# A change to a kernel

A Trainium2 kernel in Tile for eight cores. Each change is traced through the code before it is run; then its result is given, and at the end why.

## The inputs

From the reference program:

~~~python
kernel_name = 'mk_vit_tower_postln_d1_tok_img768_r4_9994be'
~~~

The reference program's inputs, by name, type and shape, before any split over the cores:

~~~text
x: bfloat16 [64, 3, 128, 128]
L0_tok_patch_w: bfloat16 [192, 3, 16, 16]
L0_tok_patch_b: bfloat16 [192]
L0_tok_ln_g: bfloat16 [192]
L0_tok_ln_b: bfloat16 [192]
L0_tok_qkv_w: bfloat16 [192, 576]
L0_tok_qkv_b: bfloat16 [576]
L0_tok_proj_w: bfloat16 [192, 192]
L0_tok_proj_b: bfloat16 [192]
L0_tok_ff1_w: bfloat16 [192, 768]
L0_tok_ff1_b: bfloat16 [768]
L0_tok_ff2_w: bfloat16 [768, 192]
L0_tok_ff2_b: bfloat16 [192]
L0_attn_W_qkv: bfloat16 [192, 576]
L0_attn_b_qkv: bfloat16 [576]
L0_attn_W_proj: bfloat16 [192, 192]
L0_attn_b_proj: bfloat16 [192]
L0_attn_W_gp: bfloat16 [192, 49]
L0_attn_alpha: bfloat16 [1]
L0_ffn_gate_w: bfloat16 [16, 192]
L0_ffn_w1: bfloat16 [16, 512, 192]
L0_ffn_w2: bfloat16 [16, 192, 512]
L0_ffn_w3: bfloat16 [16, 512, 192]
L0_ffn_sw1: bfloat16 [1024, 192]
L0_ffn_sw2: bfloat16 [192, 1024]
L0_ffn_sw3: bfloat16 [1024, 192]
~~~

## The kernel

This version passes the check below.

~~~python
from contextlib import ExitStack
import ml_dtypes
import numpy as np
import concourse.bass as bass
from concourse import mybir
BF = mybir.dt.bfloat16
F16 = mybir.dt.float16
F32 = mybir.dt.float32
I32 = mybir.dt.int32
U32 = mybir.dt.uint32
ALU = mybir.AluOpType
ACT = mybir.ActivationFunctionType
AX = mybir.AxisListType
PE_ENG = mybir.EngineType.PE
SP_ENG = mybir.EngineType.SP
DVE_ENG = mybir.EngineType.DVE
ALL = ("core_a", "core_b", "hbm")
NE = 16
NOV = 15
NSLOT = 2048
ROW = 256
def input_shard_spec():
    return {
        "x": (ALL, None, None, None),
        "L0_ffn_w1": (ALL, None, None),
        "L0_ffn_w2": (ALL, None, None),
        "L0_ffn_w3": (ALL, None, None),
        "L0_ffn_sw1": (ALL, None),
        "L0_ffn_sw2": (None, ALL),
        "L0_ffn_sw3": (ALL, None),
    }
def _pe_table():
    n, d = 64, 192
    pos = np.arange(n, dtype=np.float32)[:, None]
    i = np.arange(d // 2, dtype=np.float32)[None, :]
    ang = pos / np.power(np.float32(10000.0), np.float32(2.0) * i / np.float32(d))
    pe = np.zeros((n, d), np.float32)
    pe[:, 0::2] = np.sin(ang)
    pe[:, 1::2] = np.cos(ang)
    return np.concatenate([pe, pe], 0)
def _consts():
    c = np.zeros((128, 128 * 4 + 6), np.float32)
    c[:, :128] = np.eye(128)
    blk = np.full((128, 128), -1e30, np.float32)
    blk[:64, :64] = 0
    blk[64:, 64:] = 0
    c[:, 128:256] = blk
    c[:, 256:384] = np.triu(np.ones((128, 128)), 1)
    c[:, 384:512] = 1.0
    for h in range(6):
        c[16 * h : 16 * h + 16, 512 + h] = 1.0
    return c.astype(ml_dtypes.bfloat16)
F_PE, F_THR, F_64E, F_CB, F_TOK, F_ONE, F_IB, F_I16, F_MH, F_EPS, F_HM = 0, 192, 199, 215, 231, 235, 252, 492, 508, 510, 511
F_N = 517
def _fconsts():
    c = np.zeros((128, F_N), np.float32)
    c[:, F_PE : F_PE + 192] = _pe_table()
    c[:, F_THR : F_THR + 7] = 64.0 * np.arange(1, 8)
    c[:, F_64E : F_64E + 16] = 64.0 * np.arange(16)
    c[:, F_CB : F_CB + 16] = 960.0 - 64.0 * np.arange(16)
    c[:, F_TOK : F_TOK + 4] = np.arange(4)[None] * 128 + np.arange(128)[:, None]
    c[:, F_ONE : F_ONE + 17] = 1.0
    c[:, F_IB : F_IB + 240] = np.repeat(np.arange(15), 16)[None]
    c[:, F_I16 : F_I16 + 16] = np.arange(16)[None]
    c[:, F_MH : F_MH + 2] = 0.5
    c[:, F_EPS] = 1e-5
    for h in range(6):
        c[16 * h : 16 * h + 16, F_HM + h] = 1.0
    return c
def kernel(tc, ins, outs):
    nc = tc.nc
    out = outs[0]
    x_in = ins["x"]
    g = lambda n: ins["L0_" + n][:]
    V, S, P, T = nc.vector, nc.scalar, nc.gpsimd, nc.tensor
    c_dram = nc.inline_tensor(_consts(), name="k_consts")
    f_dram = nc.inline_tensor(_fconsts(), name="k_fconsts")
    R4 = range(4)
    R2 = range(2)
    TS = [slice(t * 128, (t + 1) * 128) for t in R4]
    HS = [slice(h * 256, (h + 1) * 256) for h in R2]
    with ExitStack() as es:
        cst = es.enter_context(tc.sbuf_pool(name="cst", bufs=1))
        wk = es.enter_context(tc.sbuf_pool(name="wk", bufs=4))
        w3 = es.enter_context(tc.sbuf_pool(name="w3", bufs=3))
        sm = es.enter_context(tc.sbuf_pool(name="sm", bufs=4))
        L = es.enter_context(tc.sbuf_pool(name="L", bufs=1))
        dram = es.enter_context(tc.tile_pool(name="dr", bufs=1, space=bass.MemoryType.DRAM))
        ptr = es.enter_context(tc.psum_pool(name="ptr", bufs=2))
        pmm = es.enter_context(tc.psum_pool(name="pmm", bufs=6))
        def tr_ps():
            return ptr.tile([128, 1024], BF, name="trps", tag="trps")
        def mm_ps():
            return pmm.tile([128, 512], F32, name="mmps", tag="mmps")
        def act_set(name):
            tc.keep_in_program_order(S.preload_act_table_set(name))
        NLEXP = "natural_log_exp_and_others"
        GELU = "gelu_apprx_tanh_and_others"
        SILU = "silu_and_others"
        xin = L.tile([128, 3, 1024], BF, name="xin", tag="A")
        def load_x(b, eng):
            eng.dma_start(out=xin[16 * b : 16 * b + 16], in_=x_in[b].rearrange("c (hp pp) q -> hp c (pp q)", pp=8))
        cs = cst.tile([128, 518], BF, name="cs")
        pw = L.tile([96, 2, 768], BF, name="pw", tag="pw")
        fc = cst.tile([128, F_N], F32, name="fc")
        load_x(0, nc.sync)
        load_x(6, nc.gpsimd)
        load_x(1, nc.scalar)
        load_x(2, nc.sync)
        load_x(7, nc.gpsimd)
        load_x(3, nc.scalar)
        load_x(4, nc.sync)
        load_x(5, nc.scalar)
        nc.sync.dma_start(out=pw[:], in_=g("tok_patch_w").rearrange("(s d) c p q -> d s (c p q)", s=2))
        nc.scalar.dma_start(out=cs[:], in_=c_dram[:, :])
        ident, blkmask, tri, ones = (cs[:, i * 128 : (i + 1) * 128] for i in range(4))
        id96 = ident[0:96, 0:96]
        w13n = L.tile([128, 2, 2, 4, 192], BF, name="w13n", tag="nat")
        w2n = L.tile([96, 2, 2, 512], BF, name="w2n", tag="Z")
        xa = L.tile([128, 2816], BF, name="xa", tag="r2")
        xb_ = L.tile([128, 2816], BF, name="xb_", tag="r3")
        s1n, s3n = xa[:, 2048:2240], xa[:, 2240:2432]
        s2n = xa[0:96, 2432:2688].rearrange("p (s i) -> p s i", s=2)
        nc.sync.dma_start(out=w13n[:, 0], in_=g("ffn_w1").rearrange("e (p k) d -> p e (k d)", p=128))
        nc.sync.dma_start(out=w13n[:, 1], in_=g("ffn_w3").rearrange("e (p k) d -> p e (k d)", p=128))
        nc.sync.dma_start(out=s1n, in_=g("ffn_sw1")[:, :])
        nc.sync.dma_start(out=s3n, in_=g("ffn_sw3")[:, :])
        nc.sync.dma_start(out=s2n, in_=g("ffn_sw2").rearrange("(s d) i -> d s i", s=2))
        nc.sync.dma_start(out=fc[:], in_=f_dram[:, :])
        nc.sync.dma_start(out=w2n[:], in_=g("ffn_w2").rearrange("e (s d) i -> d e s i", s=2))
        wA = L.tile([96, 2, 1408], BF, name="wA", tag="r0")
        wB = L.tile([96, 2, 1408], BF, name="wB", tag="r1")
        f1w, qkvw = wA[:, :, 0:768], wA[:, :, 768:1344]
        aqkvw, apw, pjw, gpw = wB[:, :, 0:576], wB[:, :, 576:768], wB[:, :, 768:960], wB[:, :, 960:1009]
        f2w = cst.tile([128, 6, 192], BF, name="f2w")
        gwn = cst.tile([16, 192], BF, name="gwn")
        nc.sync.dma_start(out=f1w, in_=g("tok_ff1_w").rearrange("(s d) f -> d s f", s=2))
        nc.sync.dma_start(out=f2w[:], in_=g("tok_ff2_w").rearrange("(p k) d -> p k d", p=128))
        nc.sync.dma_start(out=qkvw, in_=g("tok_qkv_w").rearrange("(s d) f -> d s f", s=2))
        nc.sync.dma_start(out=pjw, in_=g("tok_proj_w").rearrange("(s d) f -> d s f", s=2))
        nc.sync.dma_start(out=aqkvw, in_=g("attn_W_qkv").rearrange("(s d) f -> d s f", s=2))
        nc.sync.dma_start(out=apw, in_=g("attn_W_proj").rearrange("(s d) f -> d s f", s=2))
        nc.sync.dma_start(out=gpw, in_=g("attn_W_gp").rearrange("(s d) f -> d s f", s=2))
        nc.sync.dma_start(out=gwn[:], in_=g("ffn_gate_w")[:, :])
        def bcast(name, ap, n=192):
            t = cst.tile([128, n], BF, name=name)
            nc.gpsimd.dma_start(out=t[:], in_=ap.partition_broadcast(128))
            return t
        def colvec(name, ap, p, k, pat="(k p) -> p k"):
            t = cst.tile([p, k], BF, name=name)
            with nc.allow_non_contiguous_dma(reason="small bias"):
                nc.gpsimd.dma_start(out=t[:], in_=ap.rearrange(pat, p=p))
            return t
        pb_bc = bcast("pb_bc", g("tok_patch_b"))
        lg_bc = bcast("lg_bc", g("tok_ln_g"))
        lb_bc = bcast("lb_bc", g("tok_ln_b"))
        alpha = cst.tile([128, 1], BF, name="alpha")
        nc.gpsimd.dma_start(out=alpha[:], in_=g("attn_alpha").partition_broadcast(128))
        f1b = colvec("f1b", g("tok_ff1_b"), 128, 6, "(p k) -> p k")
        f2b = colvec("f2b", g("tok_ff2_b"), 96, 2)
        qkvb = colvec("qkvb", g("tok_qkv_b"), 96, 6)
        pjb = colvec("pjb", g("tok_proj_b"), 96, 2)
        aqkvb = colvec("aqkvb", g("attn_b_qkv"), 96, 6)
        apb_bc = bcast("apb_bc", g("attn_b_proj"))
        peb = cst.tile([128, 192], F32, name="peb")
        P.tensor_tensor(out=peb[:], in0=fc[:, F_PE : F_PE + 192], in1=lb_bc[:], op=ALU.add)
        io512 = cst.tile([128, 512], F16, name="io512")
        P.iota(out=io512[:], pattern=[[1, 4], [4, 128]], base=0, channel_multiplier=0, allow_small_or_imprecise_dtypes=True)
        gwt = [cst.tile([128, 128], BF, name=f"gwp{i}") for i in R4]
        for t in R4:
            P.memset(gwt[t][:], 0.0)
        xslot = dram.tile([NSLOT, ROW // 2], F32, name="xslot")
        zrow = cst.tile([128, ROW // 2], F32, name="zrow")
        P.memset(zrow[:], 0.0)
        P.memset(zrow[:, 96:97], -1.0)
        xsv = xslot[:, :].rearrange("(j p) c -> p j c", p=128)
        act_set(NLEXP)
        eps = fc[:, F_EPS : F_EPS + 1]
        def rstd(rs, var):
            S.activation(out=rs, in_=var, func=ACT.Ln, bias=eps)
            S.activation(out=rs, in_=rs, func=ACT.Exp, scale=-0.5)
        pwT = L.tile([128, 6, 192], BF, name="pwT", tag="pwT")
        xr = L.tile([128, 3, 8, 8, 16], BF, name="xr", tag="B")
        xT = [xa[:, 0:1024], xa[:, 1024:2048], xb_[:, 0:1024]]
        xT = [a.rearrange("p (h n w) -> p h n w", h=2, w=8) for a in xT]
        for j0 in range(0, 6, 3):
            ps = pmm.tile([128, 1024], BF, name="pps", tag="mmps")
            for j in range(3):
                for s in range(2):
                    T.transpose(out=ps[:, j * 192 + s * 96 : j * 192 + s * 96 + 96],
                                in_=pw[:, s, (j0 + j) * 128 : (j0 + j + 1) * 128], identity=id96)
            V.tensor_copy(out=pwT[:, j0 : j0 + 3, :], in_=ps[:, 0:576].rearrange("p (j d) -> p j d", j=3))
        for c in range(3):
            xs_ = xin[:, c].rearrange("p (pp w q) -> p w pp q", pp=8, w=8)
            V.tensor_copy(out=xr[:, c, 0:5], in_=xs_[:, 0:5])
            S.copy(out=xr[:, c, 5:8], in_=xs_[:, 5:8])
            for hw, en in ((0, V), (1, S)):
                ps = tr_ps() if hw == 0 else pmm.tile([128, 1024], BF, name="xps", tag="mmps")
                for w in range(4):
                    T.transpose(out=ps[:, w * 128 : (w + 1) * 128], in_=xr[:, c, hw * 4 + w].rearrange("p a b -> p (a b)"), identity=ident)
                o = xT[c][:, :, :, hw * 4 : hw * 4 + 4]
                i = ps[:, 0:512].rearrange("p (w bh ph) -> p ph bh w", w=4, ph=2)
                if hw == 0:
                    V.tensor_copy(out=o, in_=i)
                else:
                    S.copy(out=o, in_=i)
        x0T = L.tile([96, 2, 512], BF, name="x0T", tag="X")
        def to_T(dst, src_bf, t, on_act=False):
            ps = tr_ps()
            for s in range(2):
                T.transpose(out=ps[0:96, s * 128 : (s + 1) * 128], in_=src_bf[:, s * 96 : (s + 1) * 96], identity=ident)
            o, i = dst[:, :, TS[t]], ps[0:96, 0:256].rearrange("p (s n) -> p s n", s=2)
            if on_act:
                S.copy(out=o, in_=i)
            else:
                V.tensor_copy(out=o, in_=i)
        def stats(srcs, rs):
            mv = sm.tile([128, 2, 2], F32, name="mv")
            sts = []
            for a in srcs:
                sts.append(sm.tile([128, 6], F32, name="st"))
                V.bn_stats(out=sts[-1][:], in_=a)
            for i, st in enumerate(sts):
                V.bn_aggr(out=mv[:, i], in_=st[:])
            rstd(rs[:], mv[:, :, 1])
            return mv
        ea = cst.tile([128, 1], F32, name="ea")
        sa = cst.tile([128, 2], F32, name="sa")
        sq = cst.tile([128, 2], F32, name="sq")
        for h in R2:
            pss = []
            for t in (2 * h, 2 * h + 1):
                ps = mm_ps()
                pss.append(ps)
                T.matmul(ps[:, 0:192], lhsT=ident, rhs=pb_bc[:], start=True, stop=False)
                for j in range(6):
                    c, ph = divmod(j, 2)
                    T.matmul(ps[:, 0:192], lhsT=xT[c][:, ph].rearrange("p n w -> p (n w)")[:, TS[t]],
                             rhs=pwT[:, j, :], start=False, stop=j == 5)
            rs = sm.tile([128, 2], F32, name="rs")
            mv = stats([p[:, 0:192] for p in pss], rs)
            if h == 0:
                tc.keep_in_program_order(S.activation(out=ea[:], in_=alpha[:], func=ACT.Exp, scale=-1.0))
            else:
                act_set(GELU)
            for i in R2:
                t = 2 * h + i
                xe = w3.tile([128, 192], F32, name="xe", tag="sub")
                x0b = wk.tile([128, 192], BF, name="x0b", tag="b192")
                V.scalar_tensor_tensor(out=xe[:], in0=pss[i][:, 0:192], scalar=mv[:, i, 0:1], in1=lg_bc[:], op0=ALU.subtract, op1=ALU.mult)
                V.scalar_tensor_tensor(out=x0b[:], in0=xe[:], scalar=rs[:, i : i + 1], in1=peb[:], op0=ALU.mult, op1=ALU.add)
                to_T(x0T, x0b[:], t, on_act=True)
        w13loc = L.tile([128, 2, 2, 768], BF, name="w13loc", tag="xsT")
        w2loc = L.tile([128, 2, 4, 192], BF, name="w2loc")
        wsl = L.tile([128, 704], BF, name="wsl", tag="pwT")
        ws13loc, ws2loc = wsl[0:96, 0:512], wsl[:, 512:704]
        def moe_shared():
            ps = tr_ps()
            for s in range(2):
                for m, wn in enumerate((s1n, s3n)):
                    T.transpose(out=ps[0:96, (s * 2 + m) * 128 : (s * 2 + m + 1) * 128], in_=wn[:, s * 96 : (s + 1) * 96], identity=ident)
                T.transpose(out=ps[:, 512 + s * 96 : 512 + s * 96 + 96], in_=s2n[:, s, :], identity=id96)
            V.tensor_copy(out=ws13loc, in_=ps[0:96, 0:512])
            V.tensor_copy(out=ws2loc, in_=ps[:, 512:704])
        def moe_weights(e):
            for m in range(2):
                ps = tr_ps()
                for k in range(4):
                    T.transpose(out=ps[:, k * 128 : (k + 1) * 128], in_=w13n[:, m, e, k, 0:128], identity=ident)
                for k in range(4):
                    T.transpose(out=ps[k % 2 * 64 : k % 2 * 64 + 64, 512 + k // 2 * 128 : 640 + k // 2 * 128], in_=w13n[:, m, e, k, 128:192], identity=ident)
                V.tensor_copy(out=w13loc[:, e, m], in_=ps[:, 0:768])
            ps = tr_ps()
            for k in range(4):
                for s in range(2):
                    T.transpose(out=ps[:, k * 192 + s * 96 : k * 192 + s * 96 + 96],
                                in_=w2n[:, e, s, k:512:4], identity=id96)
            V.tensor_copy(out=w2loc[:, e], in_=ps[:, 0:768].rearrange("p (k d) -> p k d", k=4))
        w13 = cst.tile([128, 8, 3072], BF, name="w13")
        w2 = cst.tile([128, 8, 1536], BF, name="w2")
        ws13 = cst.tile([96, 8, 512], BF, name="ws13")
        ws2 = cst.tile([128, 8, 192], BF, name="ws2")
        grp = [list(range(8))]
        def moe_broadcast(e):
            pairs = [(w13[:, :, e * 1536 : (e + 1) * 1536], w13loc[:, e].rearrange("p m i -> p (m i)")),
                     (w2[:, :, e * 768 : (e + 1) * 768], w2loc[:, e].rearrange("p k d -> p (k d)"))]
            if e == 0:
                pairs = [(ws13[:], ws13loc), (ws2[:], ws2loc)] + pairs
            with tc.collective(replica_groups=grp, shared_outs=[a for a, _ in pairs], sems=len(pairs)) as cc:
                for (dst, src), sem in zip(pairs, cc.sems):
                    cc.remote_dma_broadcast_einops(dst, src, remote_sem=sem, repeat="R p f -> S p R f")
                for (dst, src), sem in zip(pairs, cc.sems):
                    cc.wait_inc(sem, 16, acquire=[dst])
        w13f = w13[:].rearrange("p r f -> p (r f)")
        w2f = w2[:].rearrange("p r f -> p (r f)")
        hT = L.tile([128, 6, 512], BF, name="hT", tag="A")
        def ff1(srcT, h):
            for m in range(6):
                ps = mm_ps()
                for s in range(2):
                    T.matmul(ps[:, 0:256], lhsT=f1w[:, s, m:768:6], rhs=srcT[:, s, HS[h]], start=s == 0, stop=s == 1)
                S.activation(out=hT[:, m, HS[h]], in_=ps[:, 0:256], func=ACT.Gelu_apprx_tanh, bias=f1b[:, m : m + 1])
        def evacT(dst, pss, bias, h, eng="VS"):
            for s in R2:
                if eng[s] == "V":
                    V.tensor_scalar(out=dst[:, s, HS[h]], in0=pss[s][0:96, 0:256], scalar1=bias[:, s : s + 1], scalar2=None, op0=ALU.add)
                else:
                    S.activation(out=dst[:, s, HS[h]], in_=pss[s][0:96, 0:256], func=ACT.Identity, bias=bias[:, s : s + 1])
        def ff2(dst, h, res=None, eng="VS"):
            pss = [mm_ps() for s in R2]
            for s in range(2):
                o = pss[s][0:96, 0:256]
                if res is not None:
                    T.matmul(o, lhsT=id96, rhs=res[:, s, HS[h]], start=True, stop=False)
                for m in range(6):
                    T.matmul(o, lhsT=f2w[:, m, s * 96 : (s + 1) * 96], rhs=hT[:, m, HS[h]], start=m == 0 and res is None, stop=m == 5)
            evacT(dst, pss, f2b, h, eng)
        ff1(x0T, 0)
        ff1(x0T, 1)
        moe_shared()
        moe_weights(0)
        moe_broadcast(0)
        act_set(NLEXP)
        yo = L.tile([96, 2, 2, 512], BF, name="yo", tag="r3")
        y1T, oT = yo[:, 0], yo[:, 1]
        for h in R2:
            ff2(y1T, h)
        pjbv = cst.tile([96, 2], F32, name="pjbv")
        ps = mm_ps()
        for s in range(2):
            for k in range(2):
                T.matmul(ps[0:96, s : s + 1], lhsT=pjw[:, k, s * 96 : (s + 1) * 96], rhs=qkvb[:, 4 + k : 5 + k], start=k == 0, stop=k == 1)
        V.tensor_tensor(out=pjbv[:], in0=ps[0:96, 0:2], in1=pjb[:], op=ALU.add)
        V.tensor_scalar_add(out=ea[:], in0=ea[:], scalar1=1.0)
        V.reciprocal(out=sa[:, 0:1], in_=ea[:])
        V.tensor_scalar(out=sa[:, 1:2], in0=sa[:, 0:1], scalar1=-1.0, scalar2=1.0, op0=ALU.mult, op1=ALU.add)
        P.tensor_tensor(out=sq[:], in0=sa[:], in1=fc[:, F_MH : F_MH + 2], op=ALU.pow)
        for t in R4:
            P.tensor_copy(out=gwt[t][:, 49:50], in_=sq[:, 0:1])
        wvT = cst.tile([96, 2, 192], BF, name="wvT")
        wvp = cst.tile([96, 2, 192], BF, name="wvp")
        bvp = cst.tile([128, 192], F32, name="bvp")
        pt = tr_ps()
        for k in range(2):
            for s in range(2):
                T.transpose(out=pt[0:96, s * 192 + k * 96 : s * 192 + k * 96 + 96], in_=aqkvw[:, k, 384 + s * 96 : 480 + s * 96], identity=id96)
        V.tensor_copy(out=wvT[:], in_=pt[0:96, 0:384].rearrange("p (s d) -> p s d", s=2))
        ps = mm_ps()
        for k in range(2):
            for s in range(2):
                T.matmul(ps[0:96, k * 192 : (k + 1) * 192], lhsT=wvT[:, s, k * 96 : (k + 1) * 96], rhs=apw[:, s, :], start=s == 0, stop=s == 1)
        V.tensor_copy(out=wvp[:], in_=ps[0:96, 0:384].rearrange("p (k d) -> p k d", k=2))
        ps = mm_ps()
        for s in range(2):
            T.matmul(ps[:, 0:192], lhsT=aqkvb[:, 4 + s : 5 + s].to_broadcast([96, 128]), rhs=apw[:, s, :], start=s == 0, stop=s == 1)
        V.tensor_copy(out=bvp[:], in_=ps[:, 0:192])
        gT = cst.tile([96, 2, 16], BF, name="gT")
        pt = tr_ps()
        for s in range(2):
            T.transpose(out=pt[0:96, s * 16 : (s + 1) * 16], in_=gwn[:, s * 96 : (s + 1) * 96], identity=ident[0:16, 0:16])
        V.tensor_copy(out=gT[:], in_=pt[0:96, 0:32].rearrange("p (s e) -> p s e", s=2))
        qk = L.tile([96, 2, 2, 512], BF, name="qk", tag="r2")
        qT, kT = qk[:, 0], qk[:, 1]
        kblk = L.tile([96, 2, 6, 512], BF, name="kblk", tag="B")
        vblk = L.tile([128, 8, 6, 2, 17], BF, name="vblk", tag="pw")
        P.memset(vblk[:], 0.0)
        P.memset(vblk[0:64, :, :, 0, 16:17], 1.0)
        P.memset(vblk[64:128, :, :, 1, 16:17], 1.0)
        KENG = "VVVVPS"
        def qkp(h):
            for s in range(2):
                pk, pq = mm_ps(), mm_ps()
                for k in range(2):
                    T.matmul(pk[0:96, 0:256], lhsT=qkvw[:, k, 192 + s * 96 : 288 + s * 96], rhs=y1T[:, k, HS[h]], start=k == 0, stop=k == 1)
                if h == 0:
                    V.tensor_scalar(out=kT[:, s, HS[h]], in0=pk[0:96, 0:256], scalar1=qkvb[:, 2 + s : 3 + s], scalar2=None, op0=ALU.add)
                else:
                    S.activation(out=kT[:, s, HS[h]], in_=pk[0:96, 0:256], func=ACT.Identity, bias=qkvb[:, 2 + s : 3 + s])
                for k in range(2):
                    T.matmul(pq[0:96, 0:256], lhsT=qkvw[:, k, s * 96 : s * 96 + 96], rhs=y1T[:, k, HS[h]], start=k == 0, stop=k == 1)
                S.activation(out=qT[:, s, HS[h]], in_=pq[0:96, 0:256], func=ACT.Identity, bias=qkvb[:, s : s + 1])
        def kbl(h):
            for s in range(2):
                for c, en in enumerate(KENG):
                    o, i, m = kblk[:, s, c, HS[h]], kT[:, s, HS[h]], fc[0:96, F_HM + c : F_HM + c + 1]
                    if en == "S":
                        S.activation(out=o, in_=i, func=ACT.Copy, scale=m)
                    else:
                        (V if en == "V" else P).tensor_scalar(out=o, in0=i, scalar1=m, scalar2=None, op0=ALU.mult)
        e_bf = [wk.tile([128, 12, 64], BF, name="e_bf") for t in R4]
        def scores(t):
            for s in R2:
                ps = mm_ps()
                for i in range(2):
                    b = 2 * t + i
                    T.matmul(ps[i * 64 : i * 64 + 64, 0:384], lhsT=qT[:, s, b * 64 : (b + 1) * 64], rhs=kblk[:, s, :, b * 64 : (b + 1) * 64], start=True, stop=True)
                mx = sm.tile([128, 6], F32, name="mx")
                sv = ps[:, 0:384].rearrange("p (h k) -> p h k", h=6)
                V.reduce_max(out=mx[:], in_=sv, axis=AX.X)
                sub = w3.tile([128, 6, 64], F32, name="sub")
                V.tensor_tensor(out=sub[:], in0=sv, in1=mx[:].unsqueeze(2).to_broadcast([128, 6, 64]), op=ALU.subtract)
                S.activation(out=e_bf[t][:, s * 6 : (s + 1) * 6, :], in_=sub[:], func=ACT.Exp, scale=0.25)
        def vproj(bp):
            ps = mm_ps()
            for hp in range(2):
                for i in range(2):
                    b = bp * 2 + i
                    for k in range(2):
                        T.matmul(ps[hp * 64 : hp * 64 + 64, i * 96 : (i + 1) * 96], lhsT=y1T[:, k, b * 64 : (b + 1) * 64],
                                 rhs=qkvw[:, k, 384:576].rearrange("p (h two d) -> p h two d", two=2, d=16)[:, :, hp, :], start=k == 0, stop=k == 1)
            for hp in range(2):
                sl = slice(hp * 64, hp * 64 + 64)
                S.copy(out=vblk[sl, bp * 2 : bp * 2 + 2, :, hp, 0:16], in_=ps[sl, 0:192].rearrange("p (i h d) -> p i h d", i=2, d=16))
        pT, obs = {}, {}
        def avT(t):
            ps = tr_ps()
            for hp in range(6):
                T.transpose(out=ps[:, hp * 128 : (hp + 1) * 128], in_=e_bf[t][:, 2 * hp : 2 * hp + 2, :].rearrange("p a k -> p (a k)"), identity=ident)
            pT[t] = w3.tile([128, 6, 128], BF, name="pT")
            S.copy(out=pT[t][:], in_=ps[:, 0:768].rearrange("p (h q) -> p h q", h=6))
        def avM(t):
            po = mm_ps()
            for i in range(2):
                for hp in range(6):
                    T.matmul(po[i * 64 : i * 64 + 64, hp * 34 : (hp + 1) * 34], lhsT=pT[t][:, hp, i * 64 : (i + 1) * 64],
                             rhs=vblk[:, 2 * t + i, hp, :, :].rearrange("p a d -> p (a d)"), start=True, stop=True)
            pov = po[:, 0:204].rearrange("p (h d) -> p h d", d=17)
            ri = sm.tile([128, 12, 1], F32, name="ri")
            V.reciprocal(out=ri[:], in_=pov[:, :, 16:17])
            obs[t] = wk.tile([128, 192], BF, name="ob", tag="b192")
            V.tensor_tensor(out=obs[t][:].rearrange("p (h d) -> p h d", d=16), in0=pov[:, :, 0:16], in1=ri[:].to_broadcast([128, 12, 16]), op=ALU.mult)
        def avO(t):
            to_T(oT, obs[t][:], t, on_act=t < 2)
        x1T = L.tile([96, 2, 512], BF, name="x1T", tag="X1")
        def proj(h, eng):
            pss = [mm_ps() for s in R2]
            for s in range(2):
                o = pss[s][0:96, 0:256]
                T.matmul(o, lhsT=id96, rhs=x0T[:, s, HS[h]], start=True, stop=False)
                for k in range(2):
                    T.matmul(o, lhsT=pjw[:, k, s * 96 : (s + 1) * 96], rhs=oT[:, k, HS[h]], start=False, stop=k == 1)
            evacT(x1T, pss, pjbv, h, eng)
        H1o = L.tile([96, 2, 2, 512], BF, name="H1o", tag="r3")
        H1T = H1o[:, 0]
        qkp(0)
        qkp(1)
        kbl(0)
        scores(0)
        kbl(1)
        vproj(0)
        scores(1)
        vproj(1)
        avT(0)
        scores(2)
        avM(0)
        avT(1)
        vproj(2)
        vproj(3)
        avO(0)
        scores(3)
        avM(1)
        avT(2)
        avO(1)
        avM(2)
        proj(0, "VS")
        avT(3)
        act_set(GELU)
        avO(2)
        avM(3)
        avO(3)
        ff1(x1T, 0)
        proj(1, "VV")
        ff1(x1T, 1)
        act_set(NLEXP)
        ff2(H1T, 0, res=x1T, eng="VV")
        ff2(H1T, 1, res=x1T)
        moe_weights(1)
        moe_broadcast(1)
        ht = L.tile([128, 4, 2, 2, 128], BF, name="ht", tag="Z")
        scale2 = 192 ** -0.5
        qk2 = L.tile([96, 2, 2, 512], BF, name="qk2", tag="r2")
        q2T, k2T = qk2[:, 0], qk2[:, 1]
        H2T = L.tile([96, 2, 512], BF, name="H2T", tag="X")
        rowf = L.tile([128, 2, 4, ROW // 2], F32, name="rowf", tag="nat")
        rowt = rowf[:].bitcast(BF)
        P.memset(rowf[:, :, :, 98:128], 0.0)
        for k in range(2):
            P.tensor_copy(out=rowf[:, k, :, 96], in_=fc[:, F_TOK : F_TOK + 4])
        def qk2proj(h):
            for s in range(2):
                pq, pk = mm_ps(), mm_ps()
                for k in range(2):
                    T.matmul(pq[0:96, 0:256], lhsT=aqkvw[:, k, s * 96 : s * 96 + 96], rhs=H1T[:, k, HS[h]], start=k == 0, stop=k == 1)
                S.activation(out=q2T[:, s, HS[h]], in_=pq[0:96, 0:256], func=ACT.Identity, bias=aqkvb[:, s : s + 1])
                for k in range(2):
                    T.matmul(pk[0:96, 0:256], lhsT=aqkvw[:, k, 192 + s * 96 : 288 + s * 96], rhs=H1T[:, k, HS[h]], start=k == 0, stop=k == 1)
                V.tensor_scalar(out=k2T[:, s, HS[h]], in0=pk[0:96, 0:256], scalar1=aqkvb[:, 2 + s : 3 + s], scalar2=scale2, op0=ALU.add, op1=ALU.mult)
        v2a = L.tile([128, 2, 2, 192], BF, name="v2a", tag="X1")
        e2, v2, egs, rsm, gps, hps, wbs, pggs = {}, {}, {}, {}, {}, {}, {}, {}
        def g1a(h):
            pgp, psc = gps[h] = mm_ps(), mm_ps()
            for i in R2:
                t = 2 * h + i
                for k in range(2):
                    T.matmul(pgp[:, i * 64 : i * 64 + 49], lhsT=q2T[:, k, TS[t]], rhs=gpw[:, k, :], start=k == 0, stop=k == 1)
            for i in R2:
                t = 2 * h + i
                o = psc[:, i * 128 : 128 + i * 128]
                T.matmul(o, lhsT=ident, rhs=blkmask, start=True, stop=False)
                for k in range(2):
                    T.matmul(o, lhsT=q2T[:, k, TS[t]], rhs=k2T[:, k, TS[t]], start=False, stop=k == 1)
        def g1b(h):
            pgp, psc = gps[h]
            nm = sm.tile([128, 2, 2], F32, name="nm")
            pgp = pgp[:, 0:128].rearrange("p (i e) -> p i e", i=2)[:, :, 0:49]
            V.reduce_max(out=nm[:, 0], in_=pgp, axis=AX.X, negate=True)
            V.reduce_max(out=nm[:, 1], in_=psc[:, 0:256].rearrange("p (i e) -> p i e", i=2), axis=AX.X, negate=True)
            egs[h] = w3.tile([128, 2, 49], F32, name="eg")
            e2[h] = w3.tile([128, 2, 128], F32, name="e2", tag="sub")
            su = sm.tile([128, 2, 2], F32, name="su")
            for i in R2:
                S.activation(out=egs[h][:, i], in_=pgp[:, i], func=ACT.Exp, bias=nm[:, 0, i : i + 1], accum_out=su[:, 0, i : i + 1])
            for i in R2:
                S.activation(out=e2[h][:, i], in_=psc[:, i * 128 : 128 + i * 128], func=ACT.Exp, bias=nm[:, 1, i : i + 1], accum_out=su[:, 1, i : i + 1])
            rsm[h] = sm.tile([128, 2, 2], F32, name="rsm")
            for a in R2:
                V.reciprocal(out=rsm[h][:, a], in_=su[:, a])
                if a == 0:
                    for i in R2:
                        V.tensor_scalar(out=gwt[2 * h + i][:, 0:49], in0=egs[h][:, i], scalar1=rsm[h][:, 0, i : i + 1], scalar2=sq[:, 1:2], op0=ALU.mult, op1=ALU.mult)
        def gv(h):
            pv = mm_ps()
            for i in R2:
                for k in range(2):
                    T.matmul(pv[:, i * 192 : (i + 1) * 192], lhsT=H1T[:, k, TS[2 * h + i]], rhs=wvp[:, k, :], start=k == 0, stop=k == 1)
            v2[h] = v2a[:, h]
            V.tensor_tensor(out=v2[h], in0=pv[:, 0:384].rearrange("p (i d) -> p i d", i=2), in1=bvp[:].unsqueeze(1).to_broadcast([128, 2, 192]), op=ALU.add)
            for i in R2:
                ph = hps[2 * h + i] = mm_ps()
                T.matmul(ph[:, 0:192], lhsT=ident, rhs=apb_bc[:], start=True, stop=False)
                for k in range(2):
                    T.matmul(ph[:, k * 96 : (k + 1) * 96], lhsT=H1T[:, k, TS[2 * h + i]], rhs=id96, start=False, stop=False)
        def g2a(h):
            pt = tr_ps()
            for i in R2:
                T.transpose(out=pt[:, i * 128 : (i + 1) * 128], in_=gwt[2 * h + i][:], identity=ident)
            gwT = w3.tile([128, 2, 128], BF, name="gwT", tag="pT")
            S.copy(out=gwT[:], in_=pt[:, 0:256].rearrange("p (i n) -> p i n", i=2))
            pgg = pggs[h] = mm_ps()
            for i in R2:
                T.matmul(pgg[:, i * 128 : (i + 1) * 128], lhsT=gwT[:, i], rhs=gwT[:, i], start=True, stop=True)
        def g2b(h):
            wbs[h] = wk.tile([128, 2, 128], BF, name="wb", tag="e_bf")
            for i in R2:
                V.scalar_tensor_tensor(out=wbs[h][:, i], in0=e2[h][:, i], scalar=rsm[h][:, 1, i : i + 1], in1=pggs[h][:, i * 128 : (i + 1) * 128], op0=ALU.mult, op1=ALU.mult)
            pt = tr_ps()
            for i in R2:
                T.transpose(out=pt[:, i * 128 : (i + 1) * 128], in_=wbs[h][:, i], identity=ident)
            wT = wk.tile([128, 2, 128], BF, name="wT", tag="e_bf")
            V.tensor_copy(out=wT[:], in_=pt[:, 0:256].rearrange("p (i n) -> p i n", i=2))
            for i in R2:
                T.matmul(hps[2 * h + i][:, 0:192], lhsT=wT[:, i], rhs=v2[h][:, i], start=False, stop=True)
        def norm_a(a0, a1):
            rs = sm.tile([128, 2], F32, name="rs")
            mv = stats([a0, a1], rs)
            return rs, mv
        def norm_b(o0, o1, a0, a1, rs, mv):
            nb = sm.tile([128, 1], F32, name="nb")
            V.tensor_scalar(out=nb[:], in0=mv[:, 1, 0:1], scalar1=rs[:, 1:2], scalar2=-1.0, op0=ALU.mult, op1=ALU.mult)
            S.activation(out=o1, in_=a1, func=ACT.Identity, scale=rs[:, 1:2], bias=nb[:])
            V.tensor_scalar(out=o0, in0=a0, scalar1=mv[:, 0, 0:1], scalar2=rs[:, 0:1], op0=ALU.subtract, op1=ALU.mult)
        mx8 = cst.tile([128, 4, 8], F32, name="mx8")
        i8 = cst.tile([128, 4, 8], U32, name="i8")
        def lnh(h):
            t = 2 * h
            a = hps[t][:, 0:192], hps[t + 1][:, 0:192]
            norm_b(rowt[:, 0, t, 0:192], rowt[:, 0, t + 1, 0:192], *a, *norm_a(*a))
            pt = tr_ps()
            for i in R2:
                for s in range(2):
                    T.transpose(out=pt[0:96, s * 256 + i * 128 : s * 256 + (i + 1) * 128], in_=rowt[:, 0, t + i, s * 96 : (s + 1) * 96], identity=ident)
            V.tensor_copy(out=H2T[:, :, HS[h]], in_=pt[0:96, 0:512].rearrange("p (s n) -> p s n", s=2))
            P.tensor_copy(out=rowt[:, 1, t : t + 2, 0:192], in_=rowt[:, 0, t : t + 2, 0:192])
            pg = mm_ps()
            for i in R2:
                for k in range(2):
                    T.matmul(pg[:, i * 16 : (i + 1) * 16], lhsT=H2T[:, k, TS[t + i]], rhs=gT[:, k, :], start=k == 0, stop=k == 1)
            pgs[h] = pg
            for i in R2:
                V.max(out=mx8[:, t + i], in_=pg[:, i * 16 : (i + 1) * 16])
            for i in R2:
                V.max_index(out=i8[:, t + i], in_max=mx8[:, t + i], in_values=pg[:, i * 16 : (i + 1) * 16])
        pgs = {}
        qk2proj(0)
        g1a(0)
        g1b(0)
        qk2proj(1)
        gv(0)
        g2a(0)
        g1a(1)
        g1b(1)
        g2b(0)
        gv(1)
        g2a(1)
        lnh(0)
        g2b(1)
        lnh(1)
        es.enter_context(tc.manual_schedule(engines={PE_ENG, DVE_ENG}))
        oh = cst.tile([128, 2, 4, 16], F32, name="oh")
        i16 = fc[:, F_I16 : F_I16 + 16]
        for k in range(2):
            V.tensor_tensor(out=oh[:, k], in0=i16.unsqueeze(1).to_broadcast([128, 4, 16]),
                            in1=i8[:, :, k].unsqueeze(2).to_broadcast([128, 4, 16]), op=ALU.is_equal)
        msk = cst.tile([128, 4, 16], BF, name="msk")
        V.tensor_tensor(out=msk[:], in0=oh[:, 0], in1=oh[:, 1], op=ALU.add)
        pp = mm_ps()
        mskf = msk[:].rearrange("p t e -> p (t e)")
        T.matmul(pp[:, 0:64], lhsT=tri, rhs=mskf, start=True, stop=False, skip_group_check=True)
        for t in R4:
            T.matmul(pp[:, 16 * (t + 1) : 80], lhsT=ones, rhs=msk[:, t].unsqueeze(1).to_broadcast([128, 4 - t, 16]),
                     start=False, stop=t == 3, skip_group_check=True)
        ex = cst.tile([128, 4, 17], F32, name="ex")
        es_ = sm.tile([128, 4], F32, name="es_")
        for h in R2:
            V.tensor_tensor(out=ex[:, 2 * h : 2 * h + 2, 0:16], in0=pgs[h][:, 0:32].rearrange("p (t e) -> p t e", t=2),
                            in1=mx8[:, 2 * h : 2 * h + 2, 0:1].to_broadcast([128, 2, 16]), op=ALU.subtract)
        V.tensor_tensor(out=ex[:, :, 16], in0=mx8[:, :, 1], in1=mx8[:, :, 0], op=ALU.subtract)
        S.activation(out=ex[:], in_=ex[:], func=ACT.Exp)
        tmp = wk.tile([128, 16, 7], F32, name="tmp", tag="e_bf")
        nov = cst.tile([128, 17], F32, name="nov")
        P.memset(nov[:, 0:1], 0.0)
        ovi = cst.tile([128, 17], F32, name="ovi")
        bb = cst.tile([128, 16], F32, name="bb")
        sl_ = cst.tile([128, 4, 16], F32, name="sl_")
        ps2 = cst.tile([128, 4, 16], F32, name="ps2")
        slf = sm.tile([128, 8], F32, name="slf")
        slu = cst.tile([128, 8], U32, name="slu")
        ppv = pp[:, 0:64].rearrange("p (t e) -> p t e", t=4)
        V.tensor_tensor(out=tmp[:], in0=pp[:, 64:80].unsqueeze(2).to_broadcast([128, 16, 7]),
                        in1=fc[:, F_THR : F_THR + 7].unsqueeze(1).to_broadcast([128, 16, 7]), op=ALU.is_gt)
        V.tensor_tensor(out=ps2[:], in0=ppv, in1=fc[:, F_64E : F_64E + 16].unsqueeze(1).to_broadcast([128, 4, 16]), op=ALU.add)
        V.reduce_sum(out=nov[:, 1:17], in_=tmp[:], axis=AX.X)
        V.reduce_sum(out=es_[:], in_=ex[:, :, 0:16], axis=AX.X)
        V.tensor_tensor_scan(out=ovi[:], data0=fc[:, F_ONE : F_ONE + 17], data1=nov[:], initial=0.0, op0=ALU.mult, op1=ALU.add)
        V.reciprocal(out=rowf[:, 0, :, 97], in_=es_[:])
        V.scalar_tensor_tensor(out=bb[:], in0=ovi[:, 0:16], scalar=64.0, in1=fc[:, F_CB : F_CB + 16], op0=ALU.mult, op1=ALU.add)
        V.tensor_tensor(out=rowf[:, 1, :, 97], in0=ex[:, :, 16], in1=rowf[:, 0, :, 97], op=ALU.mult)
        V.scalar_tensor_tensor(out=sl_[:], in0=ppv, scalar=64.0, in1=bb[:].unsqueeze(1).to_broadcast([128, 4, 16]), op0=ALU.is_ge, op1=ALU.mult)
        V.tensor_tensor(out=sl_[:], in0=sl_[:], in1=ps2[:], op=ALU.add)
        V.tensor_tensor(out=oh[:].rearrange("p k t e -> p k (t e)"), in0=oh[:].rearrange("p k t e -> p k (t e)"),
                        in1=sl_[:].rearrange("p t e -> p (t e)").unsqueeze(1).to_broadcast([128, 2, 64]), op=ALU.mult)
        V.reduce_sum(out=slf[:], in_=oh[:].rearrange("p k t e -> p (k t) e"), axis=AX.X)
        V.tensor_copy(out=slu[:], in_=slf[:])
        ebt = w3.tile([1, 15, 16], F32, name="ebt", tag="sub")
        V.tensor_tensor(out=ebt[:], in0=ovi[0:1, 1:17].unsqueeze(1).to_broadcast([1, 15, 16]),
                        in1=fc[0:1, F_IB : F_IB + 240].rearrange("p (b e) -> p b e", b=15), op=ALU.is_le)
        eb = cst.tile([1, 15], F32, name="eb")
        V.reduce_sum(out=eb[:], in_=ebt[:], axis=AX.X)
        offs = cst.tile([1, 15], I32, name="offs")
        V.tensor_scalar(out=offs[:], in0=eb[:], scalar1=15.0, scalar2=None, op0=ALU.min)
        act_set(SILU)
        nc.sync.dma_start(out=xsv, in_=zrow[:].unsqueeze(1).to_broadcast([128, 16, ROW // 2]))
        scat = []
        for i in range(8):
            k, t = divmod(i, 4)
            d = P.indirect_dma_start(out=xslot[:, :], out_offset=bass.IndirectOffsetOnAxis(ap=slu[:, i : i + 1], axis=0),
                                     in_=rowf[:, k, t, :], in_offset=None)
            for o in scat:
                tc.declare_no_dep(d.ins, o.ins, reason="slots are distinct")
            scat.append(d)
        xs = L.tile([128, 16, ROW // 2], F32, name="xs", tag="A")
        def xread(qt, eng):
            rd = eng.dma_start(out=xs[:, qt * 4 : qt * 4 + 4], in_=xsv[:, qt * 4 : qt * 4 + 4])
            for o in scat:
                tc.add_manual_dep(rd.ins, o.ins.name, mybir.DependencyInfo(mybir.DependencyClass.Sync, mybir.DependencyReason.DATA), reason="slot rows")
            return rd
        def behind(d, o):
            tc.add_manual_dep(d.ins, o.ins.name, mybir.DependencyInfo(mybir.DependencyClass.Sync, mybir.DependencyReason.DATA), reason="order of the loads")
        xread(0, nc.scalar)
        rd2 = xread(2, nc.scalar)
        ring = {}
        NR = 6
        RT = ["r0", "r1", "r2", "r3", "nat", "B"]
        def fetch(b, after=None):
            if b >= NOV:
                return
            e = nc.values_load(offs[0:1, b : b + 1], engines=[SP_ENG], min_val=0, max_val=15)
            r = L.tile([128, 2304], BF, name="ring", tag=RT[b % NR])
            d = nc.sync.dma_start(out=r[:, 0:1536], in_=w13f[:, bass.ds(e * 1536, 1536)])
            d2 = nc.sync.dma_start(out=r[:, 1536:2304], in_=w2f[:, bass.ds(e * 768, 768)])
            if after is not None:
                behind(d, after)
                behind(d2, after)
            ring[b] = r
        for b in range(5):
            fetch(b, rd2 if b >= 2 else None)
            if b == 3:
                behind(xread(1, nc.sync), rd2)
                behind(xread(3, nc.sync), rd2)
        yacc = [mm_ps() for _ in range(2)]
        def yv(t):
            return yacc[t % 2][:, (t // 2) * 192 : (t // 2) * 192 + 192]
        for t in R4:
            for s in R2:
                T.matmul(yv(t)[:, s * 96 : (s + 1) * 96], lhsT=H2T[:, s, t:512:4], rhs=id96, start=t < 2 and s == 0, stop=False, skip_group_check=True)
        hs = L.tile([128, 8, 512], BF, name="hs", tag="B")
        for k in range(8):
            p1 = mm_ps()
            p3 = mm_ps()
            for m, p in ((0, p1), (1, p3)):
                for s in range(2):
                    T.matmul(p[:], lhsT=ws13[:, k, (s * 2 + m) * 128 : (s * 2 + m + 1) * 128], rhs=H2T[:, s, :], start=s == 0, stop=s == 1)
            sl = wk.tile([128, 512], BF, name="sl", tag="e_bf")
            S.activation(out=sl[:], in_=p1[:], func=ACT.Silu)
            V.tensor_tensor(out=hs[:, k], in0=p3[:], in1=sl[:], op=ALU.mult)
        def shared_down(ks):
            for k in ks:
                for t in R4:
                    T.matmul(yv(t), lhsT=hs[:, k, t:512:4], rhs=ws2[:, k, :], start=False, stop=False, skip_group_check=True)
        shared_down(range(6))
        xsT = L.tile([128, 2, NSLOT], BF, name="xsT", tag="xsT")
        xsb = xs[:].bitcast(BF)
        def xst(j0):
            ps = tr_ps()
            for i in R2:
                for r in R2:
                    T.transpose(out=ps[r * 64 : r * 64 + 64, 256 + i * 128 : 384 + i * 128], in_=xsb[:, j0 + i, 128:192], identity=ident)
            for i in R2:
                T.transpose(out=ps[:, i * 128 : (i + 1) * 128], in_=xsb[:, j0 + i, 0:128], identity=ident)
            S.copy(out=xsT[:, :, j0 * 128 : (j0 + 2) * 128], in_=ps[:, 0:512].rearrange("p (s n) -> p s n", s=2))
        order = [j for i in range(8) for j in (i, 8 + i)]
        def blocks(j):
            return [b for b in (2 * j, 2 * j + 1) if b < 31]
        state = {}
        def wup(b, m, o, rows=slice(0, 128)):
            o += m * 768
            return w13f[rows, b * 1536 + o : b * 1536 + o + 128] if b < 16 else ring[b - 16][rows, o : o + 128]
        def up(qs):
            phs = {q: [mm_ps(), mm_ps()] for q in qs}
            def dst(q, m, k, h):
                o = m * 256 + k // 2 * 128 + h * 64
                return phs[q][k % 2][:, o : o + 64]
            for q in qs:
                for h, b in enumerate(blocks(order[q])):
                    for m in R2:
                        for k in R4:
                            T.matmul(dst(q, m, k, h), lhsT=wup(b, m, k * 128), rhs=xsT[:, 0, b * 64 : (b + 1) * 64],
                                     start=h == m == 0 and k < 2, stop=False, skip_group_check=True)
            for q in qs:
                nb = len(blocks(order[q]))
                for h, b in enumerate(blocks(order[q])):
                    for m in R2:
                        for k in R4:
                            rows = slice(k % 2 * 64, k % 2 * 64 + 64)
                            T.matmul(dst(q, m, k, h), lhsT=wup(b, m, 512 + k // 2 * 128, rows), rhs=xsT[rows, 1, b * 64 : (b + 1) * 64],
                                     start=False, stop=True, skip_group_check=True)
                for par in R2:
                    pv = phs[q][par][:].rearrange("p (m k n) -> p m k n", m=2, k=2)[:, :, :, 0 : 64 * nb]
                    sl = w3.tile([128, 2, 128], BF, name="slb", tag="sub")
                    S.activation(out=sl[:, :, 0 : 64 * nb], in_=pv[:, 0], func=ACT.Silu)
                    V.tensor_tensor(out=ht[:, q % 4, par, :, 0 : 64 * nb], in0=pv[:, 1], in1=sl[:, :, 0 : 64 * nb], op=ALU.mult)
        def perm(q):
            j = order[q]
            c = q % 6
            pt_ = w3.tile([128, 512], BF, name="pt_", tag="pT") if c < 3 else L.tile([128, 512], BF, name="pt_", tag=("pw", "w2loc", "X1")[c - 3])
            V.tensor_scalar(out=pt_[:], in0=io512[:], scalar1=xs[:, j, 96:97], scalar2=xs[:, j, 97:98], op0=ALU.is_equal, op1=ALU.mult)
            state[q] = [pt_]
        def down(qs):
            yps = ptr.tile([128, 512], F32, name="yps", tag="trps")
            for c, q in enumerate(qs):
                for k in range(4):
                    for h, b in enumerate(blocks(order[q])):
                        w = w2f[:, b * 768 + k * 192 : b * 768 + (k + 1) * 192] if b < 16 else ring[b - 16][:, 1536 + k * 192 : 1536 + (k + 1) * 192]
                        T.matmul(yps[h * 64 : h * 64 + 64, c * 192 : (c + 1) * 192], lhsT=ht[:, q % 4, k % 2, k // 2, h * 64 : h * 64 + 64], rhs=w,
                                 start=k == 0 and c == 0, stop=k == 3, skip_group_check=True)
            for q in qs:
                for b in blocks(order[q]):
                    if b >= 16:
                        fetch(b - 16 + NR)
            ys = wk.tile([128, 2, 192], BF, name="ys", tag="b192")
            n = 64 * len(blocks(order[qs[1]]))
            if n == 128:
                S.copy(out=ys[:], in_=yps[:, 0:384].rearrange("p (c d) -> p c d", c=2))
            else:
                S.copy(out=ys[:, 0], in_=yps[:, 0:192])
                S.copy(out=ys[0:n, 1], in_=yps[0:n, 192:384])
            state[qs[0]] += [ys, 0, 128]
            state[qs[1]] += [ys, 1, n]
        def back(q):
            pt_, ys, c, n = state.pop(q)
            for t in R4:
                T.matmul(yv(t), lhsT=pt_[0:n, TS[t]], rhs=ys[0:n, c], start=False, stop=q == 15, skip_group_check=True)
        done = set()
        def need(q):
            j0 = order[min(q, 15)] // 2 * 2
            if j0 not in done:
                done.add(j0)
                xst(j0)
        need(0)
        shared_down((6,))
        need(1)
        shared_down((7,))
        fetch(5)
        up((0, 1))
        perm(0)
        perm(1)
        need(2)
        need(3)
        for q in range(0, 16, 2):
            if q < 14:
                up((q + 2, q + 3))
                perm(q + 2)
                perm(q + 3)
            down((q, q + 1))
            if q < 14:
                need(q + 4)
            if q >= 2:
                back(q - 2)
            if q < 14:
                need(q + 5)
            if q >= 2:
                back(q - 1)
        act_set(NLEXP)
        back(14)
        back(15)
        res = L.tile([128, 2, 384], BF, name="res", tag="pwT")
        every = L.tile([128, 2, 8, 384], BF, name="every", tag="B")
        ov = out.rearrange("b n d -> (b n) d").rearrange("(r p t) d -> p r (t d)", r=8, t=4)
        with tc.collective(replica_groups=grp, shared_outs=[every[:, h] for h in R2], sems=2) as cc:
            ab = [(yv(2 * h), yv(2 * h + 1)) for h in R2]
            st_ = [norm_a(*a) for a in ab]
            for h in R2:
                norm_b(res[:, h, 0:192], res[:, h, 192:384], *ab[h], *st_[h])
                cc.remote_dma_broadcast_einops(every[:, h], res[:, h], remote_sem=cc.sems[h], repeat="R p f -> S p R f")
            for h in R2:
                cc.wait_inc(cc.sems[h], 16, acquire=[every[:, h]])
        for h in R2:
            (nc.sync if h == 0 else nc.scalar).dma_start(out=ov[:, :, h * 384 : (h + 1) * 384], in_=every[:, h])
~~~

## The check

Each version is built for the chip and then run in the instruction-level simulator with its race detector on. The run must end, and the outputs must be finite and agree with the reference within bounds. A version can fail by a data race, a semaphore race, a deadlock, NaN or inf, wrong values, a read of memory that it has not written, or a refusal by the build. The simulator fills memory that was never written with NaN and refuses most reads of bytes that still belong to an earlier tile. Tile gives a tile its slot at its first write; tiles of one tag take their slots in the order in which the code first writes them, while other ready work may be reordered; a deadlock over slots is found when the kernel is built.

## Change 1, to the kernel above

~~~diff
--- before.py
+++ after.py
@@ -3,6 +3,7 @@
 import numpy as np
 import concourse.bass as bass
 from concourse import mybir
+from concourse.replica_groups import PhysicalAddress, get_dma_mask_from_physical, logical_to_physical_core_id
 BF = mybir.dt.bfloat16
 F16 = mybir.dt.float16
 F32 = mybir.dt.float32
@@ -678,6 +679,8 @@
             tc.add_manual_dep(d.ins, o.ins.name, mybir.DependencyInfo(mybir.DependencyClass.Sync, mybir.DependencyReason.DATA), reason="order of the loads")
         xread(0, nc.scalar)
         rd2 = xread(2, nc.scalar)
+        every = cst.tile([128, 2, 8, 384], BF, name="every")
+        P.memset(every[:], 0.0)
         ring = {}
         NR = 6
         RT = ["r0", "r1", "r2", "r3", "nat", "B"]
@@ -824,15 +827,22 @@
         back(14)
         back(15)
         res = L.tile([128, 2, 384], BF, name="res", tag="pwT")
-        every = L.tile([128, 2, 8, 384], BF, name="every", tag="B")
         ov = out.rearrange("b n d -> (b n) d").rearrange("(r p t) d -> p r (t d)", r=8, t=4)
         with tc.collective(replica_groups=grp, shared_outs=[every[:, h] for h in R2], sems=2) as cc:
             ab = [(yv(2 * h), yv(2 * h + 1)) for h in R2]
             st_ = [norm_a(*a) for a in ab]
             for h in R2:
                 norm_b(res[:, h, 0:192], res[:, h, 192:384], *ab[h], *st_[h])
-                cc.remote_dma_broadcast_einops(every[:, h], res[:, h], remote_sem=cc.sems[h], repeat="R p f -> S p R f")
-            for h in R2:
-                cc.wait_inc(cc.sems[h], 16, acquire=[every[:, h]])
+            for arm in tc.SwitchCoreId([mybir.EngineType.Pool]):
+                me = arm.logical % 8
+                phys = [logical_to_physical_core_id(arm.logical - me + r, arm.node_id_4) for r in range(8)]
+                root = PhysicalAddress.from_phys(phys[0], node_id=arm.node_id_4)
+                for h in R2:
+                    cc.remote_dma(every[:, h, me], res[:, h], remote_sem=cc.sems[h], pid=root.pnc, routing_id=root.rid,
+                                  dma_engine_mask=get_dma_mask_from_physical(phys[me], phys[0]))
+                if me == 0:
+                    arrive = sum(get_dma_mask_from_physical(p, phys[0]).bit_count() for p in phys)
+                    for h in R2:
+                        cc.wait_inc(cc.sems[h], arrive, acquire=[every[:, h]])
         for h in R2:
             (nc.sync if h == 0 else nc.scalar).dma_start(out=ov[:, :, h * 384 : (h + 1) * 384], in_=every[:, h])
~~~

### Trace

1. The hunks in order.
 - The import adds three address helpers.
 - After `rd2 = xread(2, nc.scalar)`, `every` becomes a `cst` tile `[128, 2, 8, 384]` BF and gets `P.memset(every[:], 0.0)`.
 - Near the end, the `every` under tag "B" of pool `L` goes away.
 - The two `remote_dma_broadcast_einops` calls and the unconditional `wait_inc(..., 16, ...)` are replaced by a per-core switch on Pool. Each core sends `res[:, h]` to `every[:, h, me]` of one address, and only the arm with `me == 0` waits. Semaphores `cc.sems[0]` and `cc.sems[1]` stay. No PSUM bank is touched.

2. Space: does `cst` still fit? The tile is 2·8·384·2 = 12288 bytes per partition. Tag "B" does not shrink, since `kblk` is 2·6·512·2 = 12288. The full sum follows, with sizes padded to 32.
 - `cst`, weights: w13 49152, w2 24576, ws13 8192, ws2 3072, together 84992.
 - `cst`, the rest: cs 1056, fc 2080, f2w 2304, gwn 384, four broadcasts 1536, six small vectors 192, peb 768, io512 1024, gwt 1024, zrow 512, ea/sa/sq 96, pjbv 32, wvT/wvp/bvp 2304, gT 64, mx8 and i8 256, oh 512, msk 128, ex 288, nov and ovi 192, bb 64, sl_ and ps2 512, slu 32, eb and offs 128. That is 15488, so `cst` holds 100480.
 - `L`: A 8192, pw 3264, nat 6144, Z 4096, r0 to r3 22528, pwT 2304, B 12288, X 2048, X1 2048, xsT 8192, w2loc 3072, together 74176.
 - `wk`: 4·(768 + 1536) = 9216. `w3`: 3·(1536 + 1536 + 416) = 10464. `sm`: 4·384 = 1536.
 - The old total is 195872 and the new one 208160. The Trainium skill's SBUF page gives 224 KiB less 16 KiB of descriptor scratch, which is about 208 KiB. The margin is about 4,700 bytes, so the tile fits.

3. Is the memset legal, and does it delay anything dangerously? It writes 6144 bf16 elements per partition in SBUF on GpSimd, which may write SBUF. Its Pool neighbours are the eight scatters before it and the later collective with its switch. No later Pool compute instruction feeds the block loop. This closes as a matter of time only.

4. Can a peer's remote write land in core 0's `every` before core 0's memset has finished? The memset is a local write of `every`, and the tile is named in `shared_outs=[every[:, h] for h in R2]`. The collective's ready signal depends on accesses of the shared outputs, exactly where a release of the slot formerly stood. The memset is also traced long before the collective. Each half of `every` is named there, so both are covered.

5. Shapes of a send. `every[:, h, me]` is `[128, 384]` and `res[:, h]` is `[128, 384]`, both BF. With me = 0, h = 0 the run is columns 0..383. With me = 3, h = 1 it starts at element 8·384 + 3·384 = 4224. With me = 7, h = 1 it starts at 5760 and ends at 6144, the tile's end. Slots of different senders are disjoint, so on core 0 all 16 rectangles are filled once.

6. Is `res` complete when it is sent? `norm_b` writes `res[:, h, 192:384]` on ScalarE and `res[:, h, 0:192]` on VectorE for both h before the switch is traced. The send reads those same bytes under the same name, so the dependency is recorded.

7. Semaphore counts. `arrive` sums `get_dma_mask_from_physical(p, phys[0]).bit_count()` over the eight senders, and each sender passes the mask of the same pair `(phys[me], phys[0])`. The wait therefore asks for one increment per engine of every sender, provided each engine posts one. The Trainium skill's DMA page says each participating engine's last descriptor is a +1 that lands after that engine's data, and only the full count means all data landed. The wait uses the full count on a semaphore separate per h, so an early pass by partial increments is not visible. The body of `remote_dma` is left out, so its posting for such masks is not shown.

8. Could a core hang? On core 0, eight senders reach each semaphore, itself included through me = 0. On cores 1..7 no wait stands in the arm and nothing arrives on their semaphores. The removed waits go with the removed broadcasts to those cores. No wait lacks its increments. How `tc.collective` treats a semaphore waited on in only one arm is not printed.

9. Order of the final stores. On core 0, `acquire=[every[:, h]]` sits in the arm that precedes the `dma_start` of `ov`. The store reads `every[:, h]`, so it follows the acquire. On the other cores it follows the memset. Neither reads unwritten bytes.

10. What do cores 1..7 store? For core 3 the writers of its own `every` are listed. The memset writes zeros everywhere. Its own `remote_dma(every[:, h, me], ..., pid=root.pnc, routing_id=root.rid)` goes to core 0's address, not its own. No other core addresses core 3, because `root` is always built from `phys[0]`. So `every` on core 3 holds only zeros.

11. Is that store guarded? The last loop, `(nc.sync if h == 0 else nc.scalar).dma_start(out=ov[...], in_=every[:, h])`, stands outside the switch. It runs on all eight cores over the whole of `out`. On core 0 it writes all 512·8 rows correctly. On cores 1 to 7 it writes zeros over every row. Before the change, `repeat="R p f -> S p R f"` gave every core the full result.

12. Does it matter which core's output is compared? If `out` is separate per core, seven copies are zero. If it were one tensor shared by all, zeros would compete with the result. Only a comparison confined to core 0's copy would hide this. The printed check says the outputs must agree with the reference and names no core. No output sharding spec is printed beside `input_shard_spec`. The passing code's replication to every core fits outputs that are wanted on each. The zeros are finite, so no NaN arises.

13. Weighing. Space, shapes, counts and ordering close, with the address helpers and the single-arm wait resting on unprinted builder code. The certain effect on every schedule is that seven of the eight cores deliver zeros. The forecast is a finite mismatch with the reference. The chief way to a pass is that only core 0's copy is compared; then the riskiest access would be the remote writes into `every`, closed by `wait_inc(cc.sems[h], arrive, ...)`.

Verdict before the run: it gives wrong values (chance of passing: 36 in 100).

### Result

The version passed the check.

## Why change 1 passed

A near version read memory that it had not written, or went out of bounds:

~~~text
concourse.bass_interp.WorkerFailure: Worker process crashed during simulation: 5 (exit code 1), 6 (exit code 1), 8 (exit code 1)
Worker 5 raised RuntimeError: Attempt to read data for sbuf tensor every_2502 (id: 239) accessed memory that's potentially conflicting with
- hs_1331 (line 707, id: 162)
- ring_1956 (line 689, id: 204)
(The other workers' errors are in this exception's `raised`, and on stderr.)
~~~

From that version to this one:

~~~diff
--- before.py
+++ after.py
@@ -680,4 +680,6 @@
         xread(0, nc.scalar)
         rd2 = xread(2, nc.scalar)
+        every = cst.tile([128, 2, 8, 384], BF, name="every")
+        P.memset(every[:], 0.0)
         ring = {}
         NR = 6
@@ -826,5 +828,4 @@
         back(15)
         res = L.tile([128, 2, 384], BF, name="res", tag="pwT")
-        every = L.tile([128, 2, 8, 384], BF, name="every", tag="B")
         ov = out.rearrange("b n d -> (b n) d").rearrange("(r p t) d -> p r (t d)", r=8, t=4)
         with tc.collective(replica_groups=grp, shared_outs=[every[:, h] for h in R2], sems=2) as cc:
~~~

On cores 1 to 7 no send fills `every`: each send uses `pid=root.pnc, routing_id=root.rid`, built from `phys[0]`. Yet the closing `dma_start(out=ov[...], in_=every[:, h])` stands outside the switch and reads the whole tile on all eight cores. That read could most easily break, and `P.memset(every[:], 0.0)` keeps it legal.

The near version kept `every` in tag "B" without a memset. Its message names `every_2502` as conflicting with `hs_1331` and `ring_1956`, both earlier "B" tenants, on worker 5, and lists workers 6 and 8 as crashed too. These are likely non-root cores, where no local or remote write had claimed those bytes. The rule, from the check's text and the message, is that most reads of bytes still belonging to an earlier tile are refused. Moving to `cst` also gives the memset space of its own.

On core 0, eight senders fill 16 disjoint `[128, 384]` rectangles. Here `wait_inc` itself executes nothing. It makes the later store wait for `arrive`, and a dependent after the join waits for the largest arm count, to which the other arms are padded, so no core hangs.

Cores 1 to 7 still store zeros. The pass shows that the comparison does not reject them; likely it reads core 0's copy.

On a chip. No chip run of this version is shown, and a pass in the simulator leaves that open.

The trace in hindsight. Steps 10 and 11 found the zeros correctly; step 12 then chose the wrong consequence. It said "The printed check says the outputs must agree with the reference and names no core", and step 13 forecast a mismatch from it; its word "certain" covered only the zeros on seven cores, which is true. That every core's copy is compared was assumed without checking. Step 12 inferred it from the passing code's replication, which does not show that all copies are wanted. The printed edit pointed the other way: it aims every send at `phys[0]`, waits only under `if me == 0`, and zero-fills `every` so the other cores' stores read written bytes. That is a consistent gather to one root.

Step 9 placed the ordering in the wait's position inside the arm; what holds is the announced count carried to the store after the join. Step 8 took "no wait" on cores 1 to 7 as the reason nothing hangs, where the join's padding matters. Step 4 named a ready signal's dependence with no line beyond `shared_outs`. The space sum in step 2 recounts correctly to 208160 bytes.

To carry over. When a broadcast becomes a gather to one core, check that every core's later reads of the buffer have a local or remote write before them, and treat which core's output is compared as an open question rather than a certain fault.
